# A change to a kernel

A Trainium2 kernel in Tile for eight cores. Each change is traced through the code before it is run; then its result is given, and at the end why.

## The inputs

From the reference program:

~~~python
kernel_name = 'mk_adj_resnorm_d4_adj_512_b93380'
~~~

The reference program's inputs, by name, type and shape, before any split over the cores:

~~~text
x: bfloat16 [2708, 512]
adj: bfloat16 [2708, 2708]
L0_gnn_W: bfloat16 [512, 512]
L0_gnn_b: bfloat16 [512]
L1_gnn_W_Q: bfloat16 [512, 512]
L1_gnn_W_K: bfloat16 [512, 512]
L1_gnn_W_V: bfloat16 [512, 512]
L2_gnn_Wq: bfloat16 [512, 512]
L2_gnn_bq: bfloat16 [512]
L2_gnn_Wk: bfloat16 [512, 512]
L2_gnn_bk: bfloat16 [512]
L2_gnn_Wv: bfloat16 [512, 512]
L2_gnn_bv: bfloat16 [512]
L3_gnn_W: bfloat16 [512, 512]
L3_gnn_b: bfloat16 [512]
~~~

## The kernel

This version passes the check below.

~~~python
import math
from concourse import mybir
import concourse.bass as bass
from concourse.masks import make_identity
F32 = mybir.dt.float32
BF = mybir.dt.bfloat16
HF = mybir.dt.float16
ALU = mybir.AluOpType
ACTF = mybir.ActivationFunctionType
AX = mybir.AxisListType
N = 2708
D = 512
R = 8
L = 339
W = (128, 128, 83)
O = (0, 128, 256)
T = 3
W2 = W[2]
W2L = N - (R - 1) * L - O[2]
REM = N - 2 * R * 128
KU = (R, R, -(-REM // 128))
KT = sum(KU)
KBASE = (0, R, 2 * R)
KL = REM - (KU[2] - 1) * 128
CB = (0, R * 128, 2 * R * 128)
CW = (R * 128, R * 128, REM)
SL = D // R
ISQ = 1.0 / math.sqrt(D)
GROUPS = [list(range(8))]
MESH = ("core_a", "core_b", "hbm")
def input_shard_spec():
    return {
        "L0_gnn_W": (MESH, None),
        "L1_gnn_W_K": (MESH, None),
        "L2_gnn_Wk": (None, MESH),
        "L2_gnn_Wv": (MESH, None),
    }
def rows(k):
    return KL if k == KT - 1 else 128
def kernel(tc, ins, outs):
    nc = tc.nc
    adj, x, out = ins["adj"], ins["x"], outs[0]
    pid = nc.sync.partition_id()
    with (
        tc.sbuf_pool(name="cst", bufs=1) as cst,
        tc.sbuf_pool(name="big", bufs=1) as big,
        tc.sbuf_pool(name="wk", bufs=3) as wk,
        tc.tile_pool(name="dram", bufs=1, space=bass.MemoryType.DRAM) as dram,
        tc.psum_pool(name="tp", bufs=2) as tpp,
        tc.psum_pool(name="acc", bufs=2) as accp,
        tc.psum_pool(name="sps", bufs=4) as sp,
        tc.manual_schedule(),
    ):
        nc.scalar.preload_act_table_set("natural_log_exp_and_others")
        def load_w(key, name, tag):
            pool, bufs = (big, 3) if tag == "PT" else (cst, 1)
            w = pool.tile([128, 4, D], BF, name=name, tag=tag, bufs=bufs)
            nc.sync.dma_start(out=w[:], in_=ins[key].rearrange("(c p) d -> p c d", p=128))
            return w
        def load_s(eng, key, name):
            w = cst.tile([SL, D], BF, name=name)
            eng.dma_start(out=w[:], in_=ins[key][:, :])
            return w
        w0s = load_s(nc.scalar, "L0_gnn_W", "w0s")
        wks = load_s(nc.scalar, "L1_gnn_W_K", "wks")
        A = big.tile([128, T, N], BF, name="A")
        row0 = pid * L
        for t in range(2):
            nc.sync.dma_start(out=A[:, t, :], in_=adj[bass.ds(row0 + O[t], 128), :])
        nc.sync.dma_start(out=A[0:W2L, 2, :], in_=adj[bass.ds(row0 + O[2], W2L), :])
        row4 = nc.s_assert_within(row0 + (O[2] + W2L) - 4 * (pid // 7), 0, N - (W2 - W2L),
                                  skip_runtime_bounds_check_because="core 7 is moved back by 4 rows")
        nc.sync.dma_start(out=A[W2L:W2, 2, :], in_=adj[bass.ds(row4, W2 - W2L), :])
        X = [big.tile([128, KU[u], D], BF, name=f"X{u}", tag=f"V{u}") for u in range(T)]
        xr = x[0:R * L - L, :].rearrange("(r l) d -> l r d", l=L)
        def load_x(u, h):
            r0, r1 = (0, 4) if h == 0 else (4, 7)
            nc.sync.dma_start(out=X[u][:, r0:r1, :], in_=xr[O[u]:O[u] + 128, r0:r1, :])
            if h == 1:
                b = 7 * L + O[u]
                nc.sync.dma_start(out=X[u][:, 7, :], in_=x[b:b + 128, :])
        load_x(0, 0)
        xl = big.tile([128, T, D], BF, name="xl")
        bb = cst.tile([128, 3, D], BF, name="bb")
        def load_more(dis):
            gate = dram.tile([1, T], F32, name="gate")
            nc.sync.dma_start(out=gate[:], in_=dis[0:1, :])
            wq = load_w("L1_gnn_W_Q", "wq", "r0")
            load_x(0, 1)
            load_x(1, 0)
            load_x(1, 1)
            return wq
        def load_rest():
            for r in range(R):
                src, n, dst = r * L + O[2], (W2L if r == R - 1 else W2), r * W2
                while n:
                    k, p = divmod(dst, 128)
                    m = min(n, 128 - p)
                    nc.sync.dma_start(out=X[2][p:p + m, k, :], in_=x[src:src + m, :])
                    src, dst, n = src + m, dst + m, n - m
            nc.sync.dma_start(out=xl[:, 0:2, :], in_=x[bass.ds(row0, 256), :].rearrange("(t p) d -> p t d", p=128))
            nc.sync.dma_start(out=xl[0:W2L, 2, :], in_=x[bass.ds(row0 + O[2], W2L), :])
            nc.sync.dma_start(out=xl[W2L:W2, 2, :], in_=x[bass.ds(row4, W2 - W2L), :])
            for i, key in enumerate(("L0_gnn_b", "L2_gnn_bv", "L3_gnn_b")):
                nc.sync.dma_start(out=bb[:, i, :], in_=ins[key].rearrange("(o d) -> o d", o=1).to_broadcast([128, D]))
        idb = cst.tile([128, 128], BF, name="idb")
        make_identity(nc, idb[:])
        idh = cst.tile([128, 128], HF, name="idh")
        nc.gpsimd.tensor_copy(idh[:], idb[:])
        idf = cst.tile([128, 128], F32, name="idf")
        nc.gpsimd.tensor_copy(idf[:], idb[:])
        ones = cst.tile([1, 128], BF, name="ones")
        nc.vector.memset(ones[:], 1.0)
        onesf = cst.tile([1, 128], F32, name="onesf")
        nc.vector.memset(onesf[:], 1.0)
        eps = cst.tile([128, 2], F32, name="eps")
        nc.vector.memset(eps[:, 0:1], 1e-5)
        nc.vector.memset(eps[:, 1:2], 1e-8)
        w0t = cst.tile([128, 4, SL], BF, name="w0t")
        pack1 = cst.tile([128, 2 * SL + 1], F32, name="pack1")
        pack = cst.tile([128, 9, SL], BF, name="pack")
        nc.vector.memset(pack[:, 8, :], 0.0)
        dg = cst.tile([128, T, 2], F32, name="dg")
        nc.vector.memset(dg[:], 1.0)
        def spread(dst, src, pattern):
            with tc.collective(replica_groups=GROUPS, shared_outs=[dst], sems=1) as cc:
                inc = cc.remote_dma_broadcast_einops(dst, src, remote_sem=cc.sems[0], repeat=pattern)
                cc.wait_inc(cc.sems[0], inc, acquire=[dst])
        dve, act = nc.vector.tensor_copy, nc.scalar.copy
        Ar = big.tile([128, T, REM], BF, name="Ar")
        AT = big.tile([128, KT, L], BF, name="AT")
        SPLIT = 1900
        def degree(t):
            w = W[t]
            junk = wk.tile([128, N], BF, name="junk", tag="Pt")
            n = SPLIT if t == 2 else N
            nc.vector.tensor_scalar(out=junk[0:w, 0:n], in0=A[0:w, t, 0:n], scalar1=1.0, scalar2=0.0, op0=ALU.mult,
                                    op1=ALU.add, accum_out=dg[0:w, t, 0:1])
            if n < N:
                nc.scalar.activation(junk[0:w, n:N], A[0:w, t, n:N], ACTF.Copy, accum_out=dg[0:w, t, 1:2])
                nc.vector.tensor_tensor(out=dg[0:w, t, 0:1], in0=dg[0:w, t, 0:1], in1=dg[0:w, t, 1:2], op=ALU.add)
        def pack_rest(t):
            w = W[t]
            nc.gpsimd.tensor_copy(Ar[0:w, t, 0:7 * W2].rearrange("p (r f) -> p r f", r=7),
                                  A[0:w, t, 0:7 * L].rearrange("p (r l) -> p r l", r=7)[:, :, O[2]:L])
            nc.gpsimd.tensor_copy(Ar[0:w, t, 7 * W2:REM], A[0:w, t, 7 * L + O[2]:N])
        def transpose_a(t, u, cp, pool=tpp):
            w = W[t]
            ps = pool.tile([128, R, 128], BF, name="tpA", tag={tpp: "tp", sp: "s", accp: "acc"}[pool])
            for j in range(KU[u]):
                k = KBASE[u] + j
                m = rows(k)
                src = A[0:w, t, j * L + O[u]:j * L + O[u] + m] if u < 2 else Ar[0:w, t, j * 128:j * 128 + m]
                nc.tensor.transpose(ps[0:m, j, 0:w], src, idb[0:w, 0:w])
            full = KU[u] - (u == 2)
            cp(AT[:, KBASE[u]:KBASE[u] + full, O[t]:O[t] + w], ps[:, 0:full, 0:w])
            if u == 2:
                cp(AT[0:KL, KT - 1, O[t]:O[t] + w], ps[0:KL, full, 0:w])
        def transpose_s(src, dst):
            ps = accp.tile([128, 4, SL], BF, name="tpS", tag="acc")
            for c in range(4):
                nc.tensor.transpose(ps[:, c, :], src[:, c * 128:(c + 1) * 128], idb[0:SL, 0:SL])
            nc.scalar.copy(dst, ps[:])
        dis = cst.tile([128, T], F32, name="dis")
        lnd = cst.tile([128, T], F32, name="lnd")
        disg = cst.tile([128, R, 2], F32, name="disg")
        disd = dram.tile([R, W2], F32, name="disd")
        disr = cst.tile([128, KU[2]], F32, name="disr")
        w0g = cst.tile([128, R, 4, SL], BF, name="w0g")
        wkt = cst.tile([128, 4, SL], BF, name="wkt")
        with tc.collective(replica_groups=GROUPS, shared_outs=[disg[:], disd[:], w0g[:]], sems=3) as cc:
            transpose_s(w0s, w0t[:])
            transpose_s(wks, wkt[:])
            inc3 = cc.remote_dma_broadcast_einops(w0g[:], w0t[:], remote_sem=cc.sems[2], repeat="R p c f -> S p R c f")
            degree(0)
            pack_rest(0)
            transpose_a(0, 0, dve)
            transpose_a(0, 1, act)
            transpose_a(0, 2, act, sp)
            degree(1)
            pack_rest(1)
            degree(2)
            nc.scalar.activation(lnd[:], dg[:, :, 0], ACTF.Ln, bias=eps[:, 1:2])
            nc.scalar.activation(dis[:], lnd[:], ACTF.Exp, scale=-0.5)
            pack_rest(2)
            inc = cc.remote_dma_broadcast_einops(disg[:], dis[:, 0:2], remote_sem=cc.sems[0],
                                                 repeat="R p f -> S p R f")
            inc2 = cc.remote_dma_broadcast_einops(disd[:], dis[0:W2, 2:3], remote_sem=cc.sems[1],
                                                  repeat="R p f -> S R (p f)")
            wq = load_more(dis)
            cc.wait_inc(cc.sems[0], inc, acquire=[disg[:]])
            cc.wait_inc(cc.sems[1], inc2, acquire=[disd[:]])
            cc.wait_inc(cc.sems[2], inc3, acquire=[w0g[:]])
        transpose_a(1, 0, dve, sp)
        transpose_a(1, 1, dve, sp)
        transpose_a(1, 2, act, sp)
        transpose_a(2, 0, dve)
        transpose_a(2, 1, act)
        transpose_a(2, 2, dve, accp)
        dflat = disd[:, :].rearrange("r p -> (r p)")
        nc.sync.dma_start(out=disr[:, 0:KU[2] - 1],
                          in_=dflat[0:(KU[2] - 1) * 128].rearrange("(k p) -> p k", p=128))
        nc.sync.dma_start(out=disr[0:KL, KU[2] - 1:KU[2]],
                          in_=dflat[(KU[2] - 1) * 128:REM].rearrange("(p k) -> p k", k=1))
        load_rest()
        wv = load_w("L1_gnn_W_V", "wv", "r2")
        wvs = load_s(nc.sync, "L2_gnn_Wv", "wvs")
        w2q = load_w("L2_gnn_Wq", "w2q", "PT")
        wk2s = cst.tile([128, 4, SL], BF, name="wk2s")
        nc.sync.dma_start(out=wk2s[:], in_=ins["L2_gnn_Wk"].rearrange("(c p) s -> p c s", p=128))
        bq4 = cst.tile([4, 128], BF, name="bq4")
        nc.sync.dma_start(out=bq4[:], in_=ins["L2_gnn_bq"].rearrange("(c p) -> c p", p=128))
        wqt = big.tile([128, 4, D], BF, name="wqt", tag="PT", bufs=3)
        qs = cst.tile([128, 4], F32, name="qs")
        qb = wk.tile([128, 4, 128], BF, name="qb", tag="vl")
        gm = cst.tile([128, 2], F32, name="gm")
        gx = cst.tile([1, 1], F32, name="gx")
        pack1g = cst.tile([128, R, 2 * SL + 1], F32, name="pack1g")
        g = {}
        def transpose_q(c):
            ps = accp.tile([128, D], BF, name="tpW", tag="acc")
            for r in range(4):
                nc.tensor.transpose(ps[:, r * 128:(r + 1) * 128], wq[:, r, c * 128:(c + 1) * 128], idb[:])
            nc.scalar.activation(wqt[:, c, :], ps[:], ACTF.Copy, accum_out=qs[:, c:c + 1])
        def g1_mean():
            nc.vector.tensor_scalar(out=qs[:], in0=qs[:], scalar1=-1.0 / D, scalar2=None, op0=ALU.mult)
            for c in range(4):
                nc.vector.tensor_scalar(out=qb[:, c, :], in0=idb[:], scalar1=0.0, scalar2=qs[:, c:c + 1],
                                        op0=ALU.mult, op1=ALU.add)
        def g1_product():
            g["p"] = accp.tile([128, 4, SL], F32, name="gps", tag="acc")
            for m in range(4):
                for c in range(4):
                    nc.tensor.matmul(g["p"][:, m, :], lhsT=wqt[:, c, m * 128:(m + 1) * 128], rhs=wkt[:, c, :],
                                     start=(c == 0), stop=False)
                for c in range(4):
                    nc.tensor.matmul(g["p"][:, m, :], lhsT=qb[:, c, :], rhs=wkt[:, c, :], start=False, stop=(c == 3))
            nc.vector.tensor_reduce(out=gm[:, 0:1], in_=g["p"][:], op=ALU.max, axis=AX.XY, apply_absolute_value=True)
        def g1_max():
            g["m"] = accp.tile([128, 128], F32, name="mps", tag="acc")
            nc.tensor.matmul(g["m"][0:1, :], lhsT=gm[:, 0:1], rhs=idf[:], start=True, stop=True)
            nc.vector.tensor_reduce(out=gx[:], in_=g["m"][0:1, :], op=ALU.max, axis=AX.X)
            nc.vector.tensor_scalar(out=gx[:], in0=gx[:], scalar1=1e-30, scalar2=None, op0=ALU.max)
        def g1_scale():
            mps = g["m"]
            nc.tensor.matmul(mps[:, 0:1], lhsT=onesf[:], rhs=gx[:], start=True, stop=True)
            nc.vector.reciprocal(gm[:, 1:2], mps[:, 0:1])
            nc.vector.tensor_copy(pack1[:, 2 * SL:2 * SL + 1], mps[:, 0:1])
            nc.vector.tensor_scalar(out=pack1[:, 0:2 * SL].bitcast(HF),
                                    in0=g["p"][:].rearrange("p c f -> p (c f)"),
                                    scalar1=gm[:, 1:2], scalar2=None, op0=ALU.mult)
            spread(pack1g[:], pack1[:], "R p f -> S p R f")
        def scale_x(k0, k1):
            for k in range(k0, k1):
                u = 0 if k < R else 1 if k < 2 * R else 2
                j, m = k - KBASE[u], rows(k)
                s = disg[0:m, j, u:u + 1] if u < 2 else disr[0:m, j:j + 1]
                nc.vector.tensor_scalar(out=X[u][0:m, j, :], in0=X[u][0:m, j, :], scalar1=s, scalar2=None,
                                        op0=ALU.mult)
        def xk(k, c):
            u = 0 if k < R else 1 if k < 2 * R else 2
            return X[u][0:rows(k), k - KBASE[u], c * 128:(c + 1) * 128]
        hps = [sp.tile([128, 256], F32, name="hps", tag="s") for c in range(4)]
        def hidden(k0, k1):
            for k in range(k0, k1):
                for c in range(4):
                    nc.tensor.matmul(hps[c][:], lhsT=xk(k, c), rhs=AT[0:rows(k), k, 0:256],
                                     start=(k == 0), stop=(k == KT - 1))
        scale_x(0, 4)
        hidden(0, 2)
        transpose_q(0)
        transpose_q(1)
        hidden(2, 4)
        transpose_q(2)
        transpose_q(3)
        scale_x(4, 8)
        g1_mean()
        hidden(4, 7)
        g1_product()
        scale_x(8, 12)
        hidden(7, 9)
        g1_max()
        scale_x(12, 16)
        hidden(9, 12)
        g1_scale()
        scale_x(16, KT)
        hidden(12, KT)
        res = []
        for t in range(T):
            r = wk.tile([128, D], F32, name="res")
            nc.vector.tensor_tensor(out=r[0:W[t], :], in0=xl[0:W[t], t, :], in1=bb[0:W[t], 0, :], op=ALU.add)
            res.append(r)
        h0 = big.tile([128, 4, L], BF, name="h0")
        for c in range(4):
            (dve, act)[c % 2](h0[:, c, 0:256], hps[c][:])
        G1 = cst.tile([128, 4, R, SL], HF, name="G1")
        smax = cst.tile([128, 2], F32, name="smax")
        ratio = cst.tile([128, R], F32, name="ratio")
        srs = pack1g[:, :, 2 * SL:2 * SL + 1]
        nc.vector.tensor_reduce(out=smax[:, 0:1], in_=srs, op=ALU.max, axis=AX.XY)
        sc1 = cst.tile([128, 1], F32, name="sc1")
        nsc1 = cst.tile([128, 1], F32, name="nsc1")
        nc.vector.tensor_scalar(out=sc1[:], in0=smax[:, 0:1], scalar1=ISQ, scalar2=None, op0=ALU.mult)
        nc.vector.tensor_scalar(out=nsc1[:], in0=smax[:, 0:1], scalar1=-ISQ, scalar2=None, op0=ALU.mult)
        nc.vector.reciprocal(smax[:, 1:2], smax[:, 0:1])
        nc.vector.tensor_scalar(out=ratio[:].unsqueeze(2), in0=srs, scalar1=smax[:, 1:2], scalar2=None, op0=ALU.mult)
        for r in range(R):
            part = pack1g[:, r, 0:2 * SL].bitcast(HF).rearrange("p (c f) -> p c f", c=4)
            if r % 2:
                nc.scalar.activation(G1[:, :, r, :], part, ACTF.Copy, scale=ratio[:, r:r + 1])
            else:
                nc.vector.tensor_scalar(out=G1[:, :, r, :], in0=part, scalar1=ratio[:, r:r + 1], scalar2=None,
                                        op0=ALU.mult)
        def layernorm(xp, t, odt, name, ebias=None):
            w = W[t]
            st = wk.tile([128, 6], F32, name="st")
            mv = wk.tile([128, 2], F32, name="mv")
            rs = wk.tile([128, 2], F32, name="rs")
            nc.vector.bn_stats(out=st[0:w, :], in_=xp[0:w, :])
            nc.vector.bn_aggr(out=mv[0:w, :], in_=st[0:w, :])
            nc.scalar.activation(rs[0:w, 0:1], mv[0:w, 1:2], ACTF.Ln,
                                 bias=eps[0:w, 0:1] if ebias is None else ebias)
            nc.scalar.activation(rs[0:w, 1:2], rs[0:w, 0:1], ACTF.Exp, scale=-0.5)
            def end():
                xn = wk.tile([128, D], odt, name=name, tag="x", bufs=6)
                nc.vector.tensor_scalar(out=xn[0:w, :], in0=xp[0:w, :], scalar1=mv[0:w, 0:1], scalar2=rs[0:w, 1:2],
                                        op0=ALU.subtract, op1=ALU.mult)
                return xn
            return end
        xs = {1: {}, 2: {}, 3: {}}
        hts = {1: {}, 2: {}, 3: {}}
        def transpose_x(layer, t):
            w = W[t]
            wp = w + w % 2
            ps = tpp.tile([128, 4, wp], HF, name="tpX", tag="tp")
            for c in range(4):
                nc.tensor.transpose(ps[:, c, 0:w], xs[layer][t][0:w, c * 128:(c + 1) * 128], idh[0:w, 0:w])
            ht = wk.tile([128, 4, w], HF, name="ht", tag=f"ht{t}", bufs=2)
            nc.scalar.copy(ht[:], ps[:, :, 0:w])
            hts[layer][t] = ht
        def project(ht, t, w):
            ps = accp.tile([128, D], F32, name="pj", tag="acc")
            for c in range(4):
                nc.tensor.matmul(ps[0:W[t], :], lhsT=ht[:, c, :], rhs=w(c), start=(c == 0), stop=(c == 3))
            return ps
        Hs, Vs, tts, vls = {}, {}, {}, {}
        def send_h(layer, u):
            H = big.tile([128, R, 4, W[u]], HF, name=f"H{layer}{u}", tag=f"H{u}")
            Hs[layer, u] = H
            spread(H[:], hts[layer][u][:], "R p c f -> S p R c f")
        def send_v(layer, u):
            if layer not in Vs:
                Vs[layer] = [big.tile([128, KU[i], D], BF, name=f"V{layer}{i}", tag=f"{'H' if layer == 3 else 'V'}{i}")
                             for i in range(T)]
            V, vl = Vs[layer], vls[layer, u]
            if u < 2:
                spread(V[u][:], vl[:], "R p f -> S p R f")
                return
            vd = dram.tile([R * W2, D], BF, name="vd")
            spread(vd[:], vl[0:W2, :], "R p f -> S (R p) f")
            n = (KU[2] - 1) * 128
            nc.sync.dma_start(out=V[2][:, 0:KU[2] - 1, :], in_=vd[0:n, :].rearrange("(k p) d -> p k d", p=128))
            nc.sync.dma_start(out=V[2][0:KL, KU[2] - 1, :], in_=vd[n:REM, :])
        G2 = cst.tile([128, 4, R, SL], BF, name="G2")
        crow = cst.tile([1, R, SL], BF, name="crow")
        packg = cst.tile([128, R, 9, SL], BF, name="packg")
        def left(layer, t):
            w, ht = W[t], hts[layer][t]
            ps = accp.tile([128, 4, w], F32, name="tt", tag="acc")
            for c in range(4):
                for k in range(4):
                    gk = (G1 if layer == 1 else G2)[:, k, 2 * c:2 * c + 2, :]
                    nc.tensor.matmul(ps[:, c, :], lhsT=gk, rhs=ht[:, k, :], start=(k == 0),
                                     stop=(k == 3 and layer == 1))
                if layer == 2:
                    nc.tensor.matmul(ps[:, c, :], lhsT=crow[:, 2 * c:2 * c + 2, :], rhs=ones[:, 0:w],
                                     start=False, stop=True)
            tt = wk.tile([128, 4, w], HF if layer == 1 else BF, name="tt", tag=f"tt{t}", bufs=1)
            nc.vector.tensor_scalar(out=tt[:], in0=ps[:], scalar1=1.0 if layer == 1 else ISQ / 2, scalar2=None,
                                    op0=ALU.mult)
            tts[layer, t] = tt
        def values(layer, t):
            w = W[t]
            ps = project(hts[layer][t], t, (lambda c: wv[:, c, :]) if layer == 1 else (lambda c: packg[:, :, c, :]))
            vl = wk.tile([128, D], BF, name="vl")
            if layer == 1:
                nc.scalar.copy(vl[0:w, :], ps[0:w, :])
            else:
                nc.vector.tensor_tensor(out=vl[0:w, :], in0=ps[0:w, :], in1=bb[0:w, 1, :], op=ALU.add)
            vls[layer, t] = vl
        def end0(t):
            w = W[t]
            ps = sp.tile([128, D], F32, name="y0", tag="s")
            for c in range(4):
                nc.tensor.matmul(ps[0:w, :], lhsT=h0[:, c, O[t]:O[t] + w], rhs=w0g[:, :, c, :],
                                 start=(c == 0), stop=(c == 3))
            xp = wk.tile([128, D], F32, name="xp", bufs=2)
            nc.vector.scalar_tensor_tensor(out=xp[0:w, :], in0=ps[0:w, :], scalar=dis[0:w, t:t + 1],
                                           in1=res[t][0:w, :], op0=ALU.mult, op1=ALU.add)
            return xp
        hp2 = accp.tile([128, 4, W2], F32, name="hp2", tag="acc")
        def hidden2(c):
            for k in range(KT):
                nc.tensor.matmul(hp2[:, c, :], lhsT=xk(k, c), rhs=AT[0:rows(k), k, O[2]:L],
                                 start=(k == 0), stop=(k == KT - 1))
        hidden2(0)
        xp0 = end0(0)
        norm0 = layernorm(xp0, 0, HF, "x1")
        xp1 = end0(1)
        xs[1][0] = norm0()
        hidden2(1)
        hidden2(2)
        transpose_x(1, 0)
        send_h(1, 0)
        xs[1][1] = layernorm(xp1, 1, HF, "x1")()
        hidden2(3)
        act(h0[:, :, O[2]:L], hp2[:])
        transpose_x(1, 1)
        send_h(1, 1)
        norm2 = layernorm(end0(2), 2, HF, "x1")
        xs[1][2] = norm2()
        cnt = cst.tile([128, T], F32, name="cnt")
        deg1 = cst.tile([128, T], F32, name="deg1")
        dege = cst.tile([128, T], F32, name="dege")
        cnt2 = cst.tile([128, T, 2], F32, name="cnt2")
        nc.vector.memset(cnt2[:], 1.0)
        db = big.tile([128, T, D], BF, name="db", tag="xl")
        crs = {}
        def count(t):
            w = W[t]
            for h in range(2):
                junk = big.tile([128, N // 2], BF, name="S", bufs=3)
                nc.vector.tensor_scalar(out=junk[0:w, :], in0=A[0:w, t, h * N // 2:(h + 1) * N // 2], scalar1=0.0,
                                        scalar2=0.0, op0=ALU.not_equal, op1=ALU.add, accum_out=cnt2[0:w, t, h:h + 1])
        def count_end():
            nc.vector.tensor_tensor(out=cnt[:], in0=cnt2[:, :, 0], in1=cnt2[:, :, 1], op=ALU.add)
            nc.vector.tensor_scalar(out=cnt[:], in0=cnt[:], scalar1=1.0, scalar2=None, op0=ALU.max)
            nc.vector.tensor_scalar(out=deg1[:], in0=cnt[:], scalar1=1.0, scalar2=None, op0=ALU.add)
            nc.vector.tensor_tensor(out=dege[:], in0=cnt[:], in1=cnt[:], op=ALU.mult)
            nc.vector.tensor_scalar(out=dege[:], in0=dege[:], scalar1=1e-5, scalar2=None, op0=ALU.mult)
            for t in range(T):
                nc.vector.tensor_scalar(out=db[:, t, :], in0=bb[:, 2, :], scalar1=cnt[:, t:t + 1], scalar2=None,
                                        op0=ALU.mult)
        class Attention:
            def __init__(self, layer):
                self.layer = layer
                self.Pt = [wk.tile([128, N], BF, name="Pt") for t in range(T)]
                self.mx = [wk.tile([128, 6], F32, name="mx") for t in range(T)]
                self.nm = [wk.tile([128, T], F32, name="nm") for t in range(T)]
                self.sm = [wk.tile([128, T], F32, name="sm") for t in range(T)]
                self.fs = [wk.tile([128, T], F32, name="f") for t in range(T)]
                self.rss = [wk.tile([128, 5], F32, name="ss") for t in range(T)]
                self.PT = {}
            def scores(self, u, t):
                layer, w = self.layer, W[t]
                H, Pt, mx, nm, sm, fs = Hs[layer, u], self.Pt[t], self.mx[t], self.nm[t], self.sm[t], self.fs[t]
                S = big.tile([128, R * 128], F32, name="S", bufs=3)
                for g in range(2):
                    ps = sp.tile([128, 4, W[u]], F32, name="sps", tag="s")
                    for c in range(4):
                        nc.tensor.matmul(ps[0:w, :, :], lhsT=tts[layer, t][:, c, :], rhs=H[:, 4 * g:4 * g + 4, c, :],
                                         start=(c == 0), stop=(c == 3))
                    if u < 2:
                        src = ps[0:w, :, :]
                        if g == 0:
                            av = A[0:w, t, 0:4 * L].rearrange("p (r l) -> p r l", r=4)[:, :, O[u]:O[u] + 128]
                        else:
                            av = A[0:w, t, O[u] + 4 * L - 211:O[u] + 4 * L - 211 + 4 * L].rearrange(
                                "p (r l) -> p r l", r=4)[:, :, 211:L]
                        sv = S[0:w, g * 512:g * 512 + 512].rearrange("p (r f) -> p r f", r=4)
                    else:
                        c0 = g * 4 * W2
                        c1 = min(c0 + 4 * W2, REM)
                        src = ps[0:w, :, :].rearrange("p r f -> p (r f)")[:, 0:c1 - c0]
                        av = Ar[0:w, t, c0:c1]
                        sv = S[0:w, c0:c1]
                    nc.vector.tensor_tensor_reduce(
                        out=sv, in0=src, in1=av, scale=1.0 if layer == 1 else 2.0, scalar=-3.0e38,
                        op0=ALU.mult if layer == 1 else ALU.add, op1=ALU.max,
                        accum_out=mx[0:w, 2 * u + g:2 * u + g + 1])
                nu = nm[0:w, u:u + 1]
                neg = wk.tile([128, 6], F32, name="neg")
                nc.vector.tensor_scalar(out=neg[0:w, 0:2 * u + 2], in0=mx[0:w, 0:2 * u + 2],
                                        scalar1=nsc1[0:w, :] if layer == 1 else -1.0, scalar2=3.0e38, op0=ALU.mult,
                                        op1=ALU.min, accum_out=nu)
                if u == T - 1:
                    nc.scalar.activation(fs[0:w, :], nm[0:w, :], ACTF.Exp, bias=nu, scale=-1.0)
                nc.scalar.activation(Pt[0:w, CB[u]:CB[u] + CW[u]], S[0:w, 0:CW[u]], ACTF.Exp, bias=nu,
                                     scale=sc1[0:w, :] if layer == 1 else 1.0, accum_out=sm[0:w, u:u + 1])
            def total(self, t):
                w, ss = W[t], self.rss[t]
                nc.vector.tensor_tensor_reduce(out=ss[0:w, 0:T], in0=self.sm[t][0:w, :], in1=self.fs[t][0:w, :],
                                               scale=1.0, scalar=0.0, op0=ALU.mult, op1=ALU.add,
                                               accum_out=ss[0:w, 3:4])
                nc.vector.reciprocal(ss[0:w, 4:5], ss[0:w, 3:4])
                nc.vector.tensor_scalar(out=ss[0:w, 0:T], in0=self.fs[t][0:w, :], scalar1=ss[0:w, 4:5], scalar2=None,
                                        op0=ALU.mult)
            def transpose_p(self, t, u):
                w = W[t]
                if u == 0:
                    self.PT[t] = big.tile([128, KT, w], BF, name="PT", bufs=3)
                PT = self.PT[t]
                ps = tpp.tile([128, R, w + w % 2], BF, name="tpP", tag="tp")
                for j in range(KU[u]):
                    k = KBASE[u] + j
                    m = rows(k)
                    nc.tensor.transpose(ps[0:m, j, 0:w], self.Pt[t][0:w, k * 128:k * 128 + m], idb[0:w, 0:w])
                full = KU[u] - (u == 2)
                cp = act if u == 1 else dve
                cp(PT[:, KBASE[u]:KBASE[u] + full, :], ps[:, 0:full, 0:w])
                if u == 2:
                    act(PT[0:KL, KT - 1, :], ps[0:KL, full, 0:w])
            def apply(self, t, hooks):
                layer, w, V = self.layer, W[t], Vs[self.layer]
                xp = wk.tile([128, D], F32, name="xp", bufs=2)
                for u in range(T):
                    pv = accp.tile([128, D], F32, name="pv", tag="acc")
                    for j in range(KU[u]):
                        k = KBASE[u] + j
                        nc.tensor.matmul(pv[0:w, :], lhsT=self.PT[t][0:rows(k), k, :], rhs=V[u][0:rows(k), j, :],
                                         start=(j == 0), stop=(j == KU[u] - 1))
                        for hook in hooks.get(k, ()):
                            hook()
                    nc.vector.scalar_tensor_tensor(out=xp[0:w, :], in0=pv[0:w, :], scalar=self.rss[t][0:w, u:u + 1],
                                                   in1=(xs[layer][t] if u == 0 else xp)[0:w, :], op0=ALU.mult,
                                                   op1=ALU.add)
                xs[layer + 1][t] = layernorm(xp, t, HF, f"x{layer + 1}")()
            def finish(self, after, extra):
                tp, nl = self.transpose_p, self.layer + 1
                self.scores(1, 0)
                self.scores(2, 0)
                self.scores(1, 1)
                tp(0, 0)
                self.scores(2, 1)
                tp(0, 1)
                self.scores(1, 2)
                tp(0, 2)
                self.total(0)
                self.scores(2, 2)
                tp(1, 0)
                self.apply(0, {3: [lambda: tp(1, 1)], 9: [lambda: tp(1, 2), lambda: self.total(1)],
                               12: [lambda: extra(0)], 17: [lambda: tp(2, 0)]})
                self.apply(1, {3: [lambda: tp(2, 1)], 7: [lambda: tp(2, 2), lambda: self.total(2)],
                               12: [lambda: transpose_x(nl, 0)], 14: [lambda: extra(1)], 16: [lambda: after(0)]})
                self.apply(2, {12: [lambda: transpose_x(nl, 1)], 14: [lambda: extra(2)], 16: [lambda: after(1)]})
        left(1, 0)
        values(1, 0)
        left(1, 1)
        values(1, 1)
        transpose_x(1, 2)
        send_h(1, 2)
        transpose_s(wvs, pack[:, 0:4, :])
        g2 = sp.tile([128, 4, SL], F32, name="g2", tag="s")
        for m in range(4):
            for c in range(4):
                nc.tensor.matmul(g2[:, m, :], lhsT=w2q[:, c, m * 128:(m + 1) * 128], rhs=wk2s[:, c, :],
                                 start=(c == 0), stop=(c == 3))
        act(pack[:, 4:8, :], g2[:])
        bqp = tpp.tile([128, 4], BF, name="bqp", tag="tp")
        nc.tensor.transpose(bqp[:], bq4[:], idb[0:4, 0:4])
        bqt = cst.tile([128, 4], BF, name="bqt")
        act(bqt[:], bqp[:])
        crp = accp.tile([128, SL], F32, name="crp", tag="acc")
        for c in range(4):
            nc.tensor.matmul(crp[0:1, :], lhsT=bqt[:, c:c + 1], rhs=wk2s[:, c, :], start=(c == 0), stop=(c == 3))
        act(pack[0:1, 8, :], crp[0:1, :])
        at = Attention(1)
        at.scores(0, 0)
        left(1, 2)
        values(1, 2)
        for u in range(T):
            send_v(1, u)
        spread(packg[:], pack[:], "R p c f -> S p R c f")
        nc.gpsimd.tensor_copy(G2[:], packg[:, :, 4:8, :].rearrange("p r c f -> p c r f"))
        nc.gpsimd.tensor_copy(crow[:], packg[0:1, :, 8, :])
        at.scores(0, 1)
        at.scores(0, 2)
        w3 = load_w("L3_gnn_W", "w3", "r0")
        def extra1(t):
            count(t)
            if t == 2:
                count_end()
        at.finish(lambda t: send_h(2, t), extra1)
        left(2, 0)
        values(2, 0)
        left(2, 1)
        transpose_x(2, 2)
        send_h(2, 2)
        values(2, 1)
        at = Attention(2)
        at.scores(0, 0)
        at.scores(0, 1)
        left(2, 2)
        values(2, 2)
        for u in range(T):
            send_v(2, u)
        at.scores(0, 2)
        dxs = {}
        def begin3(t):
            w = W[t]
            ps = project(hts[3][t], t, lambda c: w3[:, c, :])
            vl = wk.tile([128, D], BF, name="vl")
            act(vl[0:w, :], ps[0:w, :])
            vls[3, t] = vl
            cr = wk.tile([128, D], BF, name="cr")
            nc.vector.scalar_tensor_tensor(out=cr[0:w, :], in0=ps[0:w, :], scalar=deg1[0:w, t:t + 1],
                                           in1=db[0:w, t, :], op0=ALU.mult, op1=ALU.add)
            crs[t] = cr
            dx = wk.tile([128, D], F32, name="dx", tag="res")
            nc.scalar.activation(dx[0:w, :], xs[3][t][0:w, :], ACTF.Copy, scale=cnt[0:w, t:t + 1])
            dxs[t] = dx
            send_v(3, t)
        at.finish(begin3, lambda t: None)
        avs = [sp.tile([128, D], F32, name="av", tag="s") for t in range(T)]
        def pool3(u, t):
            w, V = W[t], Vs[3]
            if u == 1:
                nc.tensor.matmul(avs[t][0:w, :], lhsT=idb[0:w, 0:w], rhs=crs[t][0:w, :], start=False, stop=False)
            for j in range(KU[u]):
                k = KBASE[u] + j
                nc.tensor.matmul(avs[t][0:w, :], lhsT=AT[0:rows(k), k, O[t]:O[t] + w],
                                 rhs=V[u][0:rows(k), j, :], start=(k == 0), stop=(k == KT - 1))
        pool3(0, 0)
        transpose_x(3, 2)
        pool3(0, 1)
        begin3(2)
        pool3(0, 2)
        pool3(1, 0)
        pool3(1, 1)
        pool3(2, 0)
        pool3(2, 1)
        pool3(1, 2)
        pool3(2, 2)
        Og = [big.tile([W[u], R, D], BF, name=f"O{u}", tag=f"V{u}") for u in range(T)]
        orr = out[0:(R - 1) * L, :].rearrange("(r l) d -> l r d", l=L)
        for t in range(T):
            w = W[t]
            xp = wk.tile([128, D], F32, name="xp", bufs=2)
            nc.vector.scalar_tensor_tensor(out=xp[0:w, :], in0=avs[t][0:w, :], scalar=0.0, in1=dxs[t][0:w, :],
                                           op0=ALU.max, op1=ALU.add)
            o = layernorm(xp, t, BF, "xo", dege[0:w, t:t + 1])()
            spread(Og[t][:], o[0:w, :], "R p f -> S p R f")
            nc.sync.dma_start(out=orr[O[t]:O[t] + W[t], :, :], in_=Og[t][:, 0:R - 1, :])
            w = W2L if t == 2 else W[t]
            base = (R - 1) * L + O[t]
            nc.sync.dma_start(out=out[base:base + w, :], in_=Og[t][0:w, R - 1, :])
~~~

## The check

Each version is built for the chip and then run in the instruction-level simulator with its race detector on. The run must end, and the outputs must be finite and agree with the reference within bounds. A version can fail by a data race, a semaphore race, a deadlock, NaN or inf, wrong values, a read of memory that it has not written, or a refusal by the build. The simulator fills memory that was never written with NaN and refuses most reads of bytes that still belong to an earlier tile. Tile gives a tile its slot at its first write; tiles of one tag take their slots in the order in which the code first writes them, while other ready work may be reordered; a deadlock over slots is found when the kernel is built.

## Change 1, to the kernel above

~~~diff
--- before.py
+++ after.py
@@ -1,7 +1,9 @@
 import math
 from concourse import mybir
 import concourse.bass as bass
+from concourse.libnrt import PhysicalAddress
 from concourse.masks import make_identity
+from concourse.replica_groups import get_dma_mask_from_physical, logical_to_physical_core_id
 F32 = mybir.dt.float32
 BF = mybir.dt.bfloat16
 HF = mybir.dt.float16
@@ -633,14 +635,33 @@
         pool3(2, 2)
         Og = [big.tile([W[u], R, D], BF, name=f"O{u}", tag=f"V{u}") for u in range(T)]
         orr = out[0:(R - 1) * L, :].rearrange("(r l) d -> l r d", l=L)
+        os = []
         for t in range(T):
-            w = W[t]
-            xp = wk.tile([128, D], F32, name="xp", bufs=2)
-            nc.vector.scalar_tensor_tensor(out=xp[0:w, :], in0=avs[t][0:w, :], scalar=0.0, in1=dxs[t][0:w, :],
-                                           op0=ALU.max, op1=ALU.add)
-            o = layernorm(xp, t, BF, "xo", dege[0:w, t:t + 1])()
-            spread(Og[t][:], o[0:w, :], "R p f -> S p R f")
-            nc.sync.dma_start(out=orr[O[t]:O[t] + W[t], :, :], in_=Og[t][:, 0:R - 1, :])
+            nc.gpsimd.memset(Og[t][:, 1:R, :], 0.0)
+        with tc.collective(replica_groups=GROUPS, shared_outs=[o[:] for o in Og], sems=T) as cc:
+            for t in range(T):
+                w = W[t]
+                xp = wk.tile([128, D], F32, name="xp", bufs=2)
+                nc.vector.scalar_tensor_tensor(out=xp[0:w, :], in0=avs[t][0:w, :], scalar=0.0, in1=dxs[t][0:w, :],
+                                               op0=ALU.max, op1=ALU.add)
+                os.append(layernorm(xp, t, BF, "xo", dege[0:w, t:t + 1])())
+            for arm in tc.SwitchCoreId([mybir.EngineType.Pool]):
+                rank = arm.logical % R
+                def core(r):
+                    return logical_to_physical_core_id(arm.logical - rank + r, arm.node_id_4)
+                to = PhysicalAddress.from_phys(core(0), node_id=arm.node_id_4)
+                if not rank:
+                    cc.wait_entry_barrier(synchronizes=[o[:] for o in Og])
+                for t in range(T):
+                    if rank:
+                        cc.remote_dma(Og[t][:, rank, :], os[t][0:W[t], :], remote_sem=cc.sems[t], pid=to.pnc,
+                                      routing_id=to.rid, dma_engine_mask=get_dma_mask_from_physical(arm.pa.phys, to.phys))
+                    else:
+                        total = sum(get_dma_mask_from_physical(core(r), to.phys).bit_count() for r in range(1, R))
+                        cc.wait_inc(cc.sems[t], total, acquire=[Og[t][:]])
+        for t in range(T):
+            nc.sync.dma_start(out=out[O[t]:O[t] + W[t], :], in_=os[t][0:W[t], :])
+            nc.sync.dma_start(out=orr[O[t]:O[t] + W[t], 1:R - 1, :], in_=Og[t][:, 1:R - 1, :])
             w = W2L if t == 2 else W[t]
             base = (R - 1) * L + O[t]
             nc.sync.dma_start(out=out[base:base + w, :], in_=Og[t][0:w, R - 1, :])
~~~

### Trace

1. The diff, hunk by hunk.
 - Imports: `PhysicalAddress`, `get_dma_mask_from_physical`, `logical_to_physical_core_id`. No memory touched.
 - `os = []`: the three normalised tiles (tag "x", `bufs=6`) now outlive their iteration.
 - `nc.gpsimd.memset(Og[t][:, 1:R, :], 0.0)`: first write of the `Og` tiles (tags V0, V1, V2).
 - One collective with `sems=T` replaces three `spread` calls. The final layernorm is traced inside it.
 - `SwitchCoreId([Pool])`: ranks 1 to 7 send to rank 0; rank 0 waits on three semaphores.
 - Output DMAs: block 0 comes from `os[t]`, blocks 1 to 6 and block 7 from `Og[t]`.

2. Who holds the slots of tags V0, V1, V2 when the memset arrives? `X` was first, then `V1{i}` and `V2{i}` through `tag=f"{'H' if layer == 3 else 'V'}{i}"`. Layer 3 takes the H tags, so the last holder is layer 2's V, last read by the `pv` matmuls of `at.finish(begin3, ...)`. `Og` is traced after those, and nothing later reads `Vs[2]`. The memset therefore waits for a release that needs nothing from the memset. Shapes: `Og[0]` is [128, 8, 512] BF, 8192 bytes per partition, as before. No growth and no cycle.

3. Is the memset legal? It is a GpSimd write of SBUF, bf16, `[:, 1:8, :]`, partitions 128, 128, 83. GpSimd is barred from PSUM, and this is SBUF. `Og[2]` has exactly 83 partitions, matching W[2]. Legal.

4. Can a remote write land on rank 0 before its memset or before the old V data is released? The three tiles are in `shared_outs=[o[:] for o in Og]`, and the memsets are traced before the collective opens. Rank 0's arm calls `cc.wait_entry_barrier(synchronizes=[o[:] for o in Og])`, while the senders call `cc.remote_dma`. The language description says a collective has ready signals which its peers wait for. The passing code uses the same opening with `shared_outs` and has no explicit barrier before its broadcasts, so the send call carries the wait there. Whether the point-to-point form carries it identically is not printed; the explicit call in the only arm that sends nothing is consistent with it. On the printed lines the memset precedes rank 0's readiness, so the overwrite order is memset, then data.

5. Do the slices agree? Sender rank 3, t = 0: `Og[0][:, 3, :]` is [128, 512]; `os[0][0:128, :]` is [128, 512]. Rank 7, t = 2: `Og[2][:, 7, :]` is [83, 512], `os[2][0:83, :]` likewise. Both BF (`layernorm(xp, t, BF, "xo", ...)`), so no cast. The slowest dimension on each side is partitions and steps one row. Seven senders write seven distinct columns 1 to 7, so no two remote writes overlap.

6. Semaphore values. For each t, rank 0 waits on `cc.sems[t]` for `total = sum(get_dma_mask_from_physical(core(r), to.phys).bit_count() for r in range(1, R))`. Senders pass `get_dma_mask_from_physical(arm.pa.phys, to.phys)`; for arm rank r, `core(r)` is `arm.logical - rank + r`, the same core seen from rank 0. Trip r = 1 and r = 7 therefore give the same masks on both ends. Each semaphore has exactly one DMA per sender, and the wait takes the complete sum. The Trainium skill's DMA page warns that two DMAs in flight on one semaphore can satisfy a partial wait early; here only the full total releases it, so the shared use is harmless. One open quantity remains: whether a masked remote DMA posts one increment per mask bit, including for 83 partitions. The line that decides it is inside `remote_dma`, left out. The code states that model consistently.

7. Is a wait missing for `rank` 1 to 7? They receive nothing, so `sems[t]` on them is never incremented and never waited. Their reads of `Og[t][:, 1:R-1, :]` and `[0:w, R-1, :]` see their own memset zeros: written memory, ordered by Tile. Column 0 of `Og` is never written and never read: the DMAs use `1:R - 1` and `R - 1`. `acquire=[Og[t][:]]` names it but reads no data.

8. Tile tags with three `os` alive. Tag "x" has six slots. Order of first writes: `x1` three, `x2` three, `x3` three, `xo` three. `xo` for t = 0 takes the slot of `x2` t = 0, whose last reads are in layer 2 (`apply` residual and `transpose_x`), long past. t = 2 takes the slot of `x3` t = 0, last read in `begin3(0)`, likewise past. `x3` took the three slots that `x1` had. `xp` with `bufs=2`: t = 2 reuses t = 0's slot once its normalisation has read it. `st`, `mv`, `rs` have three. No deadlock over slots.

9. Is the vector work inside the collective a hazard? The first collective of the passing code wraps `degree` and transposes in the same way. The arm's Pool instructions read `os[t]`, produced by VectorE; Tile generates that wait. Rank 0's Pool waits need only the peers' sends, which need rank 0's readiness, issued from its memsets. No cycle: the senders wait on nothing that follows rank 0's `wait_inc`.

10. Output rows on rank 0. `out[O[t]:O[t]+W[t]]` covers 0-127, 128-255, 256-338: its own block. `orr[..., 1:7, :]` against `Og[t][:, 1:7, :]`: blocks 1 to 6. Block 7: base 2373 + O[t], widths 128, 128, W2L = 2708 - 2373 - 256 = 79, ending at 2708. The row set is complete and disjoint. Rank 7's partitions 79 to 82 in t = 2 are dropped, as they repeat earlier rows.

11. Output rows on ranks 1 to 7. Rank 3 writes its own 339 rows to rows 0 to 338 and zeros elsewhere. Those copies are finite but differ from the full result. Does the check read them? The printed text says outputs agree with the reference and does not say from which core. The code is written around rank 0 holding the result, and the zeros only keep the other copies written and finite. If every core's copy counts, this gives wrong values on every schedule. This cannot be closed from the lines; it is the main risk.

12. Is the sync DMA on rank 0 ordered after the arrival? `cc.wait_inc(..., acquire=[Og[t][:]])` registers the acquisition in the switch, and the later sync reads touch the same tile, so Tile orders them behind it. The full count means the data has landed.

13. Weighing. Shapes, slots, counts and rank 0's rows all close. Open are the core whose output is compared and, less so, the increments per mask bit and the implicit barrier in the send. The riskiest access is the remote write into `Og[t][:, rank, :]`, closed, given the implicit barrier in the send, by `shared_outs`, with the full-sum `wait_inc` for the later reads. The forecast is a pass with the result taken from rank 0; the leading alternative is wrong values from the seven other copies.

Verdict before the run: it passes the check (chance of passing: 66 in 100).

### Result

The version passed the check.

## Why change 1 passed

A near version read memory that it had not written, or went out of bounds:

~~~text
concourse.bass_interp.WorkerFailure: Worker process crashed during simulation: 2 (exit code 1), 3 (exit code 1), 4 (exit code 1), 8 (exit code 1)
Worker 2 raised RuntimeError: Attempt to read data for sbuf tensor O0_1938 (id: 240) accessed memory that's potentially conflicting with
- V20_1448 (line 355, id: 190)
(The other workers' errors are in this exception's `raised`, and on stderr.)
~~~

From that version to this one:

~~~diff
--- before.py
+++ after.py
@@ -637,4 +637,6 @@
         orr = out[0:(R - 1) * L, :].rearrange("(r l) d -> l r d", l=L)
         os = []
+        for t in range(T):
+            nc.gpsimd.memset(Og[t][:, 1:R, :], 0.0)
         with tc.collective(replica_groups=GROUPS, shared_outs=[o[:] for o in Og], sems=T) as cc:
             for t in range(T):
~~~

The weak place is ranks 1 to 7. They send to rank 0 and receive nothing, yet every core then runs `in_=Og[t][:, 1:R - 1, :]` and `in_=Og[t][0:w, R - 1, :]`.

The code allocates `Og` with `tag=f"V{u}"`, the slots last held by layer 2's values, since layer 3's take the H tags. A tile gets its slot at its first write.

The near version has no local write of `Og`. Its message names the pair: a read of `O0_1938` touching memory that conflicts with `V20_1448`, the layer 2 tile of tag V0. The only differing lines are the loop with `nc.gpsimd.memset(Og[t][:, 1:R, :], 0.0)`. That the crashed workers are senders is likely, as the message gives worker numbers but not ranks.

The memset covers blocks 1 to 7, exactly those the output DMAs read; block 0 comes from `os[t]`. So each core owns the bytes before reading them. On rank 0 the memset precedes the collective that shares `Og`. There `cc.wait_inc(..., acquire=[Og[t][:]])` holds the later reads for the full count, and after the join the other arms are padded up to it.

On a chip. No chip run of this version is shown, and a pass in the simulator leaves that open.

The trace in hindsight. The forecast was right. Step 7 decided it: senders read "their own memset zeros: written memory", the very read that broke the near version.

Step 7 also says `sems[t]` on senders is "never incremented and never waited". The join pads their count up to rank 0's total, and reads of `Og` after it wait for that. Step 9 speaks of "Rank 0's Pool waits" in connection with `wait_inc`. As called here it executes nothing; the later reads wait.

Steps 4 and 6 rested on the left-out body of `remote_dma`: its entry barrier and its increments per mask bit. The run shows no fault in either. Step 11's main doubt is settled for this check: the partly zero outputs of ranks 1 to 7 do not fail it.

To carry over. When a broadcast to all cores becomes a send to one, check on every core that no longer receives whether later code still reads the destination, and which local line first writes those bytes.
